# A change to a kernel

A Trainium2 kernel in raw Bass. Each change is traced through the code before it is run; then its result is given, and at the end why.

## The inputs

The reference program's inputs, by name, type and shape:

~~~text
x: float32 [3125, 64]
src: int32 [53125]
dst: int32 [53125]
edge_attr_8: float32 [53125, 8]
L0_gnn_Wq: float32 [64, 64]
L0_gnn_bq: float32 [64]
L0_gnn_Wk: float32 [64, 64]
L0_gnn_bk: float32 [64]
L0_gnn_Wv: float32 [64, 64]
L0_gnn_bv: float32 [64]
L0_gnn_Wo: float32 [64, 64]
L0_gnn_bo: float32 [64]
L1_gnn_W_P_w: float32 [64, 128]
L1_gnn_W_P_b: float32 [128]
L1_gnn_W_pos: float32 [1, 128]
L1_gnn_qT: float32 [2, 128, 128]
L1_gnn_kT: float32 [2, 128, 128]
L1_gnn_vT: float32 [2, 128, 128]
L1_gnn_ln_scale: float32 [2, 128]
L1_gnn_ln_bias: float32 [2, 128]
L1_gnn_inv_w: float32 [128, 64]
L1_gnn_inv_b: float32 [64]
~~~

## The kernel

This version passes the check below. Parts that the changes do not touch are left out, as marked.

~~~python
from contextlib import ExitStack
import concourse.bass as bass
from concourse import mybir
P = 128
N = 3125
E = 53125
D0, H0 = 64, 8
DM, H1 = 128, 4
LAYERS = 2
NB = -(-N // P)
NPAD = NB * P
TG = 4
SLOTS = 4
RING = 10
HI = 32
W0P = 2 + H0
VW0 = D0 + H0
PB = 512 // VW0
BIG = 1.0e38
CB = 4
EC = -(-E // P)
TAIL = E - (EC - 1) * P
EG = 4
NEG = EC // EG
QUAD = 4
NQ = NEG // QUAD
T = 440
NG = T // TG
BC = 8
FAR = -1000
EARLY, BESIDE, BETWEEN = 96, 1, 8
PC = EC // 4
C = -(-NB // CB)
OWN = [(c, range(c * CB, min(c * CB + CB, NB))) for c in range(C)]
FIRST = [OWN[C - 1]] + OWN[:C - 1]
assert NB % CB == 1 and N % P and EC % (EG * QUAD) == 0 and NPAD - N < P
assert T * P + P > E + NB * (P - 1) and T % BC == 0 and BC % TG == 0
assert EC % 4 == 0 and EARLY <= PC and EARLY + NQ * BESIDE + BETWEEN < EC
def build(nc, x, src, dst, edge_attr, wq, bq, wk, bk, wv, bv, wo, bo, wp, wpb, wpos, qT, kT, vT,
          ln_scale, ln_bias, inv_w, inv_b, out):
    f32, i32, f16, bf16 = mybir.dt.float32, mybir.dt.int32, mybir.dt.float16, mybir.dt.bfloat16
    ALU = mybir.AluOpType
    ACT = mybir.ActivationFunctionType
    AX = mybir.AxisListType
    ds = bass.ds
    ctx = ExitStack()
    with ctx:
        def sb(name, shape, dt=f32):
            return ctx.enter_context(nc.sbuf_tensor(name, shape, dt))
        def dram(name, shape, dt=f32):
            return nc.dram_tensor(name, shape, dt, kind="Internal").ap()
        def sem(name):
            return ctx.enter_context(nc.semaphore(name))
        def sems(name, n):
            return [sem(f"{name}{k}") for k in range(n)]
        sorted_d = dram("sorted_d", [P * T, W0P])
        grouped_d = dram("grouped_d", [P * T, 2], i32)
        segT0_d = dram("segT0_d", [T, P], bf16)
        segT1_d = dram("segT1_d", [T, P], bf16)
        kv0_d = dram("kv0_d", [NPAD, 2 * D0])
        kv1_d = [dram(f"kv1_{l}_d", [NPAD, 2 * DM]) for l in range(LAYERS)]
        ident = sb("ident", [P, P])
        ident16 = sb("ident16", [P, P], f16)
        below = sb("below", [P, P])
        above = sb("above", [P, P])
        after = sb("after", [P, P])
# ... lines 67 to 70 left out
        node = sb("node", [P, 1])
        S0 = sb("S0", [P, T, W0P])
        rows0 = sb("rows0", [P, EC], i32)
        gate0 = sb("gate0", [P, T + 1])
        blk_bc = gate0[:, 0:T]
        seg0 = sb("seg0", [P, T])
        tiles = sb("tiles", [P, T], i32)
        blk0, off0, blk1 = tiles[0:1, :], tiles[32:33, :], tiles[64:65, :]
        span0 = sb("span0", [1, HI], i32)
        pay1 = sb("pay1", [P, EC, 2], i32)
        rows1 = sb("rows1", [P, EC], i32)
        S1 = sb("S1", [P, T, 2], i32)
        seg1 = gate0[:, 0:T]
        arena = sb("arena", [P, T * D0 + 256])
        work = sb("work", [P, 5632])
        def taker(tensor, taken):
            at = [taken]
            def take(*shape, dt=f32):
                size = 1
                for n in shape:
                    size *= n
                words = size if dt in (f32, i32) else -(-size // 2)
                ap = tensor[:, at[0]:at[0] + words]
                at[0] += words
                if dt is not f32:
                    ap = ap.bitcast(dt)[:, 0:size]
                if len(shape) == 2:
                    ap = ap.rearrange("p (a b) -> p a b", a=shape[0])
                if len(shape) == 3:
                    ap = ap.rearrange("p (a b c) -> p a b c", a=shape[0], b=shape[1])
                return ap
            return take
        take = taker(arena, 18944)
        src1, dst1 = take(EC, dt=i32), take(EC, dt=i32)
        digit_i = take(EC, dt=i32)
        khi = take(EC, dt=f16)
        klo, keyc = take(EC), take(EC)
        A16 = take(2, EG, HI, dt=f16)
        B16 = take(2, EG, P, dt=f16)
        AT = take(2, EG, P)[0:HI]
# ... lines 111 to 115 left out
        place, ratio, lane, over = (take(QUAD * EG) for _ in range(4))
        lane_i = take(QUAD * EG, dt=i32)
        cnt, incl, seed = take(P)[0:HI], take(P)[0:HI], take(P)[0:HI]
        look = take(4)[0:HI]
        tiles_i = take(2, dt=i32)[0:HI, 0:1]
        tiles_f, ends0 = (take(1)[0:HI] for _ in range(2))
        ge0 = take(T)[0:HI]
# ... lines 123 to 132 left out
        place_f = take(EC)
        blk_i, place1, hi1, lo1 = (take(EC, dt=i32) for _ in range(4))
        blk_f = take(EC, dt=f16)
        tot1, cnt1, end1, base1, ge1 = take(NB), take(NB), take(NB), take(NB), take(T)[0:NB]
        cnt1_i = take(NB, dt=i32)
        sel1, endp1 = take(NB)[0:NB], take(2)[0:NB, 0:1]
        values = arena[:, 0:T * D0].rearrange("p (t c) -> p t c", c=D0)
# ... lines 140 to 146 left out
        hs, sq = take(NB, D0), take(NB, D0)
        more_kv = [take(TG, 2 * DM) for _ in range(RING - SLOTS)]
        diff = work[:, 0:P]
        take = taker(work, 0)
        RT = take(2, TG * P)
# ... lines 152 to 171 left out
        eps = sb("eps", [P, 1])
        kv = sb("kv", [P, SLOTS, TG, 2 * DM])
        ring = [kv[:, n, :, :] for n in range(SLOTS)] + more_kv
        kv_flat = kv[:, :, :, :].rearrange("p a b c -> p (a b c)")
        hT = kv_flat[0:D0 + 2, 0:NPAD]
        fwd = kv_flat[:, 0:(H0 + 1) * (T + 2)].rearrange("p (h t) -> p h t", h=H0 + 1)
        R = sb("R", [P, SLOTS, TG, P])
# ... lines 179 to 184 left out
        CH = NB * H0 // 2
# ... lines 186 to 191 left out
        PS = ctx.enter_context(nc.psum_tensor("PS", [P, 8 * 512], f32))
# ... lines 193 to 237 left out
        s_w = sem("s_w")
        s_zero = sem("s_zero")
        s_var = sem("s_var")
        s_std = sem("s_std")
# ... lines 242 to 302 left out
        s_add = sem("s_add")
        s_kv0 = sems("s_kv0_", SLOTS)
        s_kv1 = sems("s_kv1_", RING)
        s_segb0 = sems("s_segb0_", 4)
        s_segb1 = sems("s_segb1_", 4)
        vcount = [0]
        def vstep(ins):
            vcount[0] += 1
            ins.then_inc(s_v, 1)
            nc.vector.wait_ge(s_v, vcount[0])
        def since(eng, semaphore, value):
            if value > 0:
                eng.wait_ge(semaphore, value)
        H = banks[0][0:HI, 0:P]
        KEYS = [banks[2 + n][:, 0:P] for n in range(2)]
        LOOK = [banks[4 + n][:, 0:P] for n in range(2)]
        ATP = banks[6].bitcast(f16)[0:HI, 0:EG * P].rearrange("p (j e) -> p j e", j=EG)
        MORE = [banks[n][:, 0:QUAD * EG * 3].rearrange("p (c k) -> p c k", k=3) for n in (1, 7)]
        STARTS = banks[7][0:HI, 0:1]
        BLOCKS0 = banks[7][:, 0:T]
        SPAN = banks[6][0:1, 0:HI]
        COUNTS, BEFORE = banks[7][:, 0:NB], banks[7][:, 32:32 + NB]
        BLOCKS1 = banks[7][:, 0:T]
        def loads_sync(sp):
# ... lines 327 to 337 left out
            sp.wait_ge(s_pat, 1)
            sp.dma_start(sorted_d.rearrange("(p t) w -> p t w", p=P), S0[:, :, :]).then_inc(s_fill, 16)
            sp.dma_start(grouped_d.rearrange("(p t) w -> p t w", p=P), S1[:, :, :]).then_inc(s_fill, 16)
        def sorted_sync(sp):
            sp.wait_ge(s_sc0, 16 * EC)
            sp.wait_ge(s_tab0, 16 * C)
            sp.dma_start(S0[:, :, :], sorted_d.rearrange("(p t) w -> p t w", p=P)).then_inc(s_S, 16)
        iota_h = iota16[:, 0:HI].unsqueeze(1).to_broadcast([P, EG, HI])
        def onehots(g, b):
            cols = slice(g * EG, g * EG + EG)
            nc.vector.tensor_tensor(A16[:, b, :, :], iota_h, khi[:, cols].unsqueeze(2).to_broadcast([P, EG, HI]),
                                    ALU.is_equal)
            for j in range(EG):
                done = nc.vector.tensor_scalar(B16[:, b, j, :], iota16[:, :], klo[:, g * EG + j:g * EG + j + 1],
                                               None, ALU.is_equal)
            done.then_inc(s_oh, 1)
        def keys_vector(dve):
            dve.wait_ge(s_ends, 64)
            vstep(nc.vector.tensor_scalar(digit_i, dst1, 7, None, ALU.logical_shift_right))
            vstep(nc.vector.tensor_copy(khi, digit_i))
            vstep(nc.vector.tensor_scalar(digit_i, dst1, P - 1, None, ALU.bitwise_and))
            vstep(nc.vector.tensor_copy(klo, digit_i))
            nc.vector.tensor_scalar(keyc, dst1, -2048.0, None, ALU.add).then_inc(s_key, 1)
            dve.wait_ge(s_key, 1)
            dve.wait_ge(s_fill, 32)
            nc.vector.tensor_scalar(S0[:, 0:EC, 0:1], dst1.unsqueeze(2), 1.0, None, ALU.add)
            nc.vector.tensor_copy(S0[:, 0:EC, 1:2].bitcast(i32), src1.unsqueeze(2)).then_inc(s_pay, 1)
        def sort_vector(dve):
            for g in range(NEG):
# ... lines 367 to 439 left out
        def sort_tensor(pe):
            nc.tensor.matmul(H, zeros16[:, 0:HI], zeros16, start=True, stop=True, skip_group_check=True)
            def count(b, j):
                return nc.tensor.matmul(H, A16[:, b, j, :], B16[:, b, j, :], start=False,
                                        stop=True, skip_group_check=True)
            for g in range(NEG):
# ... lines 446 to 454 left out
            def transposes(g, b):
                pe.wait_ge(s_oh, NEG + g + 1)
                since(pe, s_ats, g)
                for j in range(EG):
                    done = nc.tensor.transpose(ATP[:, j, :], A16[:, b, j, :], ident16[:, :])
                done.then_inc(s_at, 1)
# ... lines 461 to 489 left out
        def payload_scalar(act):
            act.wait_ge(s_attr, 32)
            act.wait_ge(s_fill, 32)
            nc.scalar.copy(S0[:, 0:EC - 1, 2:W0P], attr[:, 0:EC - 1, :])
            nc.scalar.copy(S0[0:TAIL, EC - 1, 2:W0P], attr[0:TAIL, EC - 1, :]).then_inc(s_pay, 1)
            act.wait_ge(s_pay, 1)
        def sort_scalar(act):
            act.wait_ge(s_key, 1)
            def diagonal(c):
                nc.scalar.activation(diag[:, c % (2 * EG), :], ident16[:, :], ACT.Copy,
                                     scale=keyc[:, c:c + 1]).then_inc(s_diag, 1)
            def transposed(g, b):
                act.wait_ge(s_at, g + 1)
                nc.scalar.copy(AT[:, b, :, :], ATP).then_inc(s_ats, 1)
            def table(n, slot):
                act.wait_ge(s_h, n)
                nc.scalar.copy(Hs[:, slot, :], H).then_inc(s_hs, 1)
# ... lines 507 to 522 left out
        def scatter0_gpsimd(gp, q):
            gp.wait_ge(s_row, q + 1)
            for c in range(q * QUAD * EG, (q + 1) * QUAD * EG):
                n = P if c < EC - 1 else TAIL
                gp.indirect_dma_start(
                    out=sorted_d, out_offset=bass.IndirectOffsetOnAxis(ap=rows0[0:n, c:c + 1], axis=0),
                    in_=S0[0:n, c, :], in_offset=None).then_inc(s_sc0, 16)
        def scatter1_gpsimd(gp, columns):
            for t in columns:
                n = P if t < EC - 1 else TAIL
                if t % PC == 0:
                    gp.wait_ge(s_row1, t // PC + 1)
                gp.indirect_dma_start(
                    out=grouped_d, out_offset=bass.IndirectOffsetOnAxis(ap=rows1[0:n, t:t + 1], axis=0),
                    in_=pay1[0:n, t, :], in_offset=None).then_inc(s_sc1, 16)
        def scatters_gpsimd(gp):
            gp.wait_ge(s_fill, 32)
            scatter1_gpsimd(gp, range(EARLY))
            gp.wait_ge(s_pay, 2)
            at = EARLY
            for q in range(NQ):
                scatter0_gpsimd(gp, q)
                scatter1_gpsimd(gp, range(at, at + BESIDE))
                at += BESIDE
            scatter1_gpsimd(gp, range(at, at + BETWEEN))
        def group_vector(dve):
            vstep(nc.vector.tensor_scalar(blk_i, src1, 7, None, ALU.logical_shift_right))
            vstep(nc.vector.tensor_copy(blk_f, blk_i))
            nc.vector.tensor_scalar(pay1[:, :, 0:1], src1.unsqueeze(2), P - 1, None, ALU.bitwise_and)
            nc.vector.tensor_copy(pay1[:, :, 1:2], dst1.unsqueeze(2))
            nc.vector.memset(ones1, 1.0)
            dve.wait_ge(s_tp, C)
            for b in range(NB):
                done = nc.vector.tensor_scalar(A1[:, b, :], blk_f, float(b), None, ALU.is_equal, ALU.add,
                                               accum_out=tot1[:, b:b + 1])
            done.then_inc(s_tot1, 1)
            dve.wait_ge(s_cnt1, 1)
            vstep(nc.vector.tensor_scalar(cnt1_i, COUNTS, float(P - 1), None, ALU.add))
            vstep(nc.vector.tensor_scalar(cnt1_i, cnt1_i, 7, None, ALU.logical_shift_right))
            vstep(nc.vector.tensor_copy(cnt1, cnt1_i))
            vstep(nc.vector.tensor_tensor_scan(end1, ones[:, 0:NB], cnt1, 0.0, ALU.mult, ALU.add))
            vstep(nc.vector.tensor_tensor(base1, end1, cnt1, ALU.subtract))
            vstep(nc.vector.scalar_tensor_tensor(base1, base1, float(P), BEFORE, ALU.mult, ALU.add))
            vstep(nc.vector.tensor_scalar(base1, base1, -1.0, None, ALU.add))
            vstep(nc.vector.scalar_tensor_tensor(sel1, end1[0:NB, :], 1.0, ident[0:NB, 0:NB], ALU.mult,
                                                 ALU.mult, accum_out=endp1))
            nc.vector.tensor_scalar(ge1, iota_t[0:NB, :], endp1, None, ALU.is_ge).then_inc(s_ge1, 1)
            for n in range(2 * NB + 1):
                group_step(dve, 0, n)
            dve.wait_ge(s_blk1, 1)
            vstep(nc.vector.tensor_scalar(blk1, BLOCKS1[64:65, :], float(NB - 1), None, ALU.min))
        def group_step(dve, k, n):
            cols = slice(k * PC, (k + 1) * PC)
            if n < NB:
                if n == 0:
                    since(dve, s_row1, k)
                    if k == 0:
                        dve.wait_ge(s_tot1, 1)
                nc.vector.tensor_tensor_scan(M1[:, n, :], ones1[:, cols], A1[:, n, cols], base1[:, n:n + 1],
                                             ALU.mult, ALU.add).then_inc(s_scan1, 1)
            elif n < 2 * NB:
                b = n - NB
                if b == 0:
                    dve.wait_ge(s_scan1, (k + 1) * NB)
                    vstep(nc.vector.tensor_copy(base1, M1[:, :, PC - 1]))
                nc.vector.tensor_tensor(M1[:, b, :], M1[:, b, :], A1[:, b, cols], ALU.mult).then_inc(s_place1, 1)
            else:
                dve.wait_ge(s_place1, (k + 1) * NB)
                vstep(nc.vector.tensor_reduce(place_f[:, cols], M1.rearrange("p b t -> p t b"), AX.X, ALU.add))
                vstep(nc.vector.tensor_copy(place1[:, cols], place_f[:, cols]))
                vstep(nc.vector.tensor_scalar(hi1[:, cols], place1[:, cols], 7, None, ALU.logical_shift_right))
                vstep(nc.vector.tensor_scalar(lo1[:, cols], place1[:, cols], P - 1, None, ALU.bitwise_and))
                nc.vector.scalar_tensor_tensor(rows1[:, cols], lo1[:, cols], float(T), hi1[:, cols], ALU.mult,
                                               ALU.add).then_inc(s_row1, 1)
        def group_tensor(pe):
            pe.wait_ge(s_tot1, 1)
            nc.tensor.matmul(COUNTS, ones[:, :], tot1, start=True, stop=True)
            nc.tensor.matmul(BEFORE, above[:, :], tot1, start=True, stop=True).then_inc(s_cnt1, 1)
            pe.wait_ge(s_ge1, 1)
            nc.tensor.matmul(BLOCKS1, ones[0:NB, :], ge1, start=True, stop=True).then_inc(s_blk1, 1)
        s_g = sem("s_g")
        gcount = [0]
        def gstep(ins):
            gcount[0] += 1
            ins.then_inc(s_g, 1)
            nc.gpsimd.wait_ge(s_g, gcount[0])
        def constants_gpsimd(gp):
            kw = dict(allow_small_or_imprecise_dtypes=True)
            nc.gpsimd.memset(src1[:, EC - 1:EC], NPAD)
            nc.gpsimd.memset(dst1[:, EC - 1:EC], NPAD).then_inc(s_tail, 1)
            nc.gpsimd.memset(xs[:, NB - 1:NB, :], 0.0).then_inc(s_zero, 1)
            nc.gpsimd.iota(diff, [[1, P]], base=0, channel_multiplier=-1, **kw)
            nc.gpsimd.iota(iota[:, :], [[1, P]], base=0, channel_multiplier=0, **kw)
            nc.gpsimd.iota(iota16[:, :], [[1, P]], base=0, channel_multiplier=0, **kw)
            nc.gpsimd.iota(iota_t, [[1, T]], base=0, channel_multiplier=0, **kw).then_inc(s_const, 1)
            nc.gpsimd.memset(eps[:, :], 1e-6).then_inc(s_zero, 1)
            nc.gpsimd.memset(S1[:, :, 0:1], FAR)
            nc.gpsimd.memset(S1[:, :, 1:2], 0)
            gstep(nc.gpsimd.memset(S0[:, :, :], 0.0))
            nc.gpsimd.memset(S0[:, :, 0:1], float(FAR)).then_inc(s_pat, 1)
        def constants_vector(dve):
            nc.vector.memset(ones[:, :], 1.0)
            nc.vector.memset(ones16[:, :], 1.0)
            nc.vector.memset(zeros16, 0.0)
            dve.wait_ge(s_const, 1)
            nc.vector.tensor_scalar(ident[:, :], diff, 0.0, None, ALU.is_equal)
            nc.vector.tensor_scalar(ident16[:, :], diff, 0.0, None, ALU.is_equal)
            nc.vector.tensor_scalar(below[:, :], diff, 0.0, None, ALU.is_lt)
            nc.vector.tensor_scalar(after[:, :], diff, 1.0, None, ALU.is_equal)
            nc.vector.tensor_scalar(node[:, :], diff[:, 0:1], -1.0, None, ALU.mult)
            nc.vector.tensor_scalar(above[:, :], diff, 0.0, None, ALU.is_gt).then_inc(s_mask, 1)
            dve.wait_ge(s_mask, 1)
        def load_weights(sp):
            def w(dst_ap, src_ap):
                sp.dma_start(dst_ap, src_ap).then_inc(s_w, 16)
                wcount[0] += 16
            rowv = lambda a: a.rearrange("(o n) -> o n", o=1)
            col = lambda a: a.rearrange("(n o) -> n o", o=1)
            for n, (m, v) in enumerate(((wq, bq), (wk, bk), (wv, bv))):
                w(W0[0:D0, n * D0:(n + 1) * D0], m)
                w(W0[D0:D0 + 1, n * D0:(n + 1) * D0], rowv(v))
            w(Wo[0:D0, :], wo)
            w(Wo[D0:D0 + 1, :], rowv(bo))
            w(Wp[0:D0, :], wp)
            w(Wp[D0:D0 + 1, :], rowv(wpb))
            w(Wp[D0 + 1:D0 + 2, :], wpos)
            for l in range(LAYERS):
                for n, m in enumerate((qT, kT, vT)):
                    w(W1[:, l, n, :], m[l])
                w(lns[:, l:l + 1], col(ln_scale[l]))
                w(lnb[:, l:l + 1], col(ln_bias[l]))
            w(lns_bc[:, :], ln_scale[0].partition_broadcast(P))
            w(lnb_bc[:, :], ln_bias[0].partition_broadcast(P))
            w(invw[:, :], inv_w)
            w(invb[:, :], inv_b.partition_broadcast(P))
        wcount = [0]
        def load_x(sp):
            sp.wait_ge(s_zero, 1)
            full = (NB - 1) * P
            sp.dma_start(xs[:, 0:NB - 1, :], x[0:full].rearrange("(b p) c -> p b c", p=P)).then_inc(s_x, 16)
            sp.dma_start(xs[0:N - full, NB - 1, :], x[full:N]).then_inc(s_x, 16)
        def norm_vector(dve, n, dev_h, dev_sq):
            if n == 0:
                vstep(nc.vector.memset(hT[D0:D0 + 2, :], 1.0))
            vstep(nc.vector.tensor_reduce(mean[:, :], xs[:, :, :], AX.X, ALU.add))
            vstep(nc.vector.tensor_scalar(mean[:, :], mean[:, :], 1.0 / D0, None, ALU.mult))
            vstep(nc.vector.tensor_tensor(dev_h, xs[:, :, :],
                                          mean[:, :].unsqueeze(2).to_broadcast([P, NB, D0]), ALU.subtract))
            vstep(nc.vector.tensor_tensor(dev_sq, dev_h, dev_h, ALU.mult))
            vstep(nc.vector.tensor_reduce(var[:, :], dev_sq, AX.X, ALU.add))
            nc.vector.tensor_scalar(var[:, :], var[:, :], 1.0 / D0, 1e-5, ALU.mult, ALU.add).then_inc(s_var, 1)
            dve.wait_ge(s_std, n + 1)
            vstep(nc.vector.reciprocal(var[:, :], var[:, :]))
            vstep(nc.vector.tensor_tensor(dev_h, dev_h,
                                          var[:, :].unsqueeze(2).to_broadcast([P, NB, D0]), ALU.mult))
            nc.vector.tensor_scalar(dev_h, dev_h, 0.0, None, ALU.max).then_inc(s_hn, 1)
        def norm_scalar(act, n):
            act.wait_ge(s_var, n + 1)
            nc.scalar.activation(var[:, :], var[:, :], ACT.Sqrt).then_inc(s_std, 1)
        def turned_scalar(act, n):
            for c, own in OWN:
                act.wait_ge(s_tp, n * C + c + 1)
                nc.scalar.copy(hT[0:D0, c * CB * P:(own[-1] + 1) * P],
                               banks[c][0:D0, 0:len(own) * P]).then_inc(s_ts, 1)
        def turned_tensor(pe, n, rows_h):
            pe.wait_ge(s_hn, n + 1)
            for c, own in OWN:
                for b in own:
                    done = nc.tensor.transpose(banks[c][0:D0, (b % CB) * P:(b % CB + 1) * P], rows_h[:, b, :],
                                               ident[:, :])
                done.then_inc(s_tp, 1)
            pe.wait_ge(s_ts, (n + 1) * C)
        def project0_tensor(pe):
            pe.wait_ge(s_w, wcount[0])
            for b in range(NB):
                since(pe, s_pjs, b - 3)
                nc.tensor.matmul(banks[b % 4][:, 0:3 * D0], hT[0:D0 + 1, b * P:(b + 1) * P], W0[:, :], start=True,
                                 stop=True).then_inc(s_pj, 1)
        def project0_scalar(act):
            for b in range(NB):
                act.wait_ge(s_pj, b + 1)
                nc.scalar.copy(q0[:, b, :], banks[b % 4][:, 0:D0])
                nc.scalar.copy(kvst[:, b, :], banks[b % 4][:, D0:3 * D0]).then_inc(s_pjs, 1)
        def tables0_sync(sp):
            for c, own in OWN:
                sp.wait_ge(s_pjs, own[-1] + 1)
                sp.dma_start(kv0_d[own[0] * P:(own[-1] + 1) * P].rearrange("(b p) c -> p b c", p=P),
                             kvst[:, own[0]:own[-1] + 1, :]).then_inc(s_tab0, 16)
        def gather0_gpsimd(gp):
            gp.wait_ge(s_tab0, 16 * C)
            gp.wait_ge(s_S, 16)
            for g in range(NG):
                since(gp, s_prod0, g - SLOTS + 1)
                since(gp, s_vc, g - SLOTS + 1)
                for j in range(TG):
                    t = g * TG + j
                    gp.indirect_dma_start(
                        out=kv[:, g % SLOTS, j, 0:2 * D0], out_offset=None, in_=kv0_d,
                        in_offset=bass.IndirectOffsetOnAxis(ap=S0[:, t, 1:2].bitcast(i32), axis=0)
                    ).then_inc(s_kv0[g % SLOTS], 16)
        def seg0_vector(dve):
            dve.wait_ge(s_S, 16)
            nodes = S0[:, :, 0:1].rearrange("p t w -> p (t w)")
            nc.vector.tensor_tensor(seg0[:, :], nodes, blk_bc, ALU.subtract).then_inc(s_seg0, 1)
            dve.wait_ge(s_seg0, 1)
            vstep(nc.vector.tensor_tensor(gate0[:, 1:T], nodes[:, 1:T], nodes[:, 0:T - 1], ALU.is_equal))
            nc.vector.memset(gate0[:, 0:1], -BIG)
            nc.vector.memset(gate0[:, T:T + 1], -BIG)
            nc.vector.tensor_scalar(gate0[:, 1:T], gate0[:, 1:T], 2 * BIG, -BIG, ALU.mult, ALU.add).then_inc(s_gate, 1)
            dve.wait_ge(s_t0, 1)
            nc.vector.tensor_copy(segT, banks[7][0:T // 4, :].rearrange("p (a e) -> p a e", a=4)).then_inc(s_t0s, 1)
        def seg_tensor(pe, seg, ready, turned):
            pe.wait_ge(ready, 1)
            n = T // 4
            for a in range(4):
                done = nc.tensor.transpose(banks[7][0:n, a * P:(a + 1) * P], seg[:, a * n:(a + 1) * n],
                                           ident[:, :])
            done.then_inc(turned, 1)
        def seg0_sync(sp):
            sp.wait_ge(s_t0s, 1)
            sp.dma_start(segT0_d.rearrange("(a p) e -> p a e", a=4), segT).then_inc(s_t0d, 16)
            sp.wait_ge(s_t0d, 16)
        def spread0_sync(sp):
            for u in range(T // BC):
                since(sp, s_RT0, (u - 3) * (BC // TG))
                sp.dma_start(segb[:, u % 4, :], segT0_d[u * BC:(u + 1) * BC, :].rearrange("t e -> (t e)")
                             .partition_broadcast(P)).then_inc(s_segb0[u % 4], 16)
        def a_vector(dve):
            def one_hot_t(g):
                u = g // (BC // TG)
                dve.wait_ge(s_segb0[u % 4], 16 * (u // 4 + 1))
                since(dve, s_qe0, g - 1)
                at = (g % (BC // TG)) * TG * P
                nc.vector.tensor_scalar(RT[:, g % 2, :], segb[:, u % 4, at:at + TG * P], node[:, 0:1], None,
                                        ALU.is_equal).then_inc(s_RT0, 1)
            one_hot_t(0)
            dve.wait_ge(s_span, 1)
            load_spans()
            for g in range(NG):
                if g + 1 < NG:
                    one_hot_t(g + 1)
                dve.wait_ge(s_kv0[g % SLOTS], 16 * TG * (g // SLOTS + 1))
                dve.wait_ge(s_qe0, g + 1)
                since(dve, s_red0, g - 1)
                nc.vector.tensor_tensor(prod[:, g % 2, :, 0:D0], kv[:, g % SLOTS, :, 0:D0],
                                        banks[g % 2][:, 0:TG * D0].rearrange("p (j c) -> p j c", j=TG),
                                        ALU.mult).then_inc(s_prod0, 1)
                dve.wait_ge(s_prod0, g + 1)
                since(dve, s_lg0, g - 1)
                nc.vector.tensor_reduce(red[:, g % 2, :].rearrange("p (j h) -> p j h", j=TG),
                                        prod[:, g % 2, :, 0:D0].rearrange("p j (h d) -> p j h d", h=H0),
                                        AX.X, ALU.add).then_inc(s_red0, 1)
                dve.wait_ge(s_red0, g + 1)
                at = S0[:, g * TG:(g + 1) * TG, 2:W0P]
                nc.vector.scalar_tensor_tensor(
                    at, red[:, g % 2, :].rearrange("p (j h) -> p j h", j=TG), (D0 // H0) ** -0.5, at,
                    ALU.mult, ALU.add).then_inc(s_lg0, 1)
        def load_tensor(table, g, most):
            _, got = nc.values_load_multi_w_load_instructions(
                table[:, g * TG:(g + 1) * TG], min_val=0, max_val=most, engines=[mybir.EngineType.PE])
            return got
        def a_tensor(pe):
            table = q0[:, :, :].rearrange("p b c -> p (b c)")
            for g in range(NG):
                blocks = load_tensor(blk0, g, NB - 1)
                pe.wait_ge(s_RT0, g + 1)
                since(pe, s_prod0, g - 1)
                for j in range(TG):
                    done = nc.tensor.matmul(banks[g % 2][:, j * D0:(j + 1) * D0], RT[:, g % 2, j * P:(j + 1) * P],
                                            table[:, ds(blocks[j] * D0, D0)], start=True, stop=True)
                done.then_inc(s_qe0, 1)
        def a_scalar(act):
            for g in range(NG):
                act.wait_ge(s_kv0[g % SLOTS], 16 * TG * (g // SLOTS + 1))
                nc.scalar.copy(values[:, g * TG:(g + 1) * TG, :], kv[:, g % SLOTS, :, D0:2 * D0]).then_inc(s_vc, 1)
        LGT = S0[:, :, 2:W0P].rearrange("p t h -> p h t")
        places0 = []
        def load_spans():
            _, got = nc.values_load_multi_w_load_instructions(
                span0[0:1, 0:NB + 1], min_val=0, max_val=T, engines=[mybir.EngineType.DVE])
            places0.extend(got)
        def runs(source_f, source_b):
            for h in range(H0):
                nc.vector.tensor_tensor_scan(fwd[:, h, 1:T + 1], gate0[:, 0:T], source_f[:, h, :], -BIG, ALU.min,
                                             ALU.max)
                done = nc.vector.tensor_tensor_scan(bwd[:, h, T:0:-1], gate0[:, T:0:-1], source_b[:, h, ::-1], -BIG,
                                                    ALU.min, ALU.max)
            vstep(done)
        def max_vector(dve):
# ... lines 812 to 816 left out
            done.then_inc(s_clear0, 1)
            nodes = S0[:, :, 0:1].rearrange("p t w -> p w t")
            for line in (fwd, bwd):
                nc.vector.tensor_copy(line[:, H0:H0 + 1, 1:T + 1], nodes)
# ... lines 821 to 868 left out
            def turn(bank, pair):
                for n, rows_h in enumerate(pair):
                    flat = rows_h[:, 0:H0, :].rearrange("p h b -> p (h b)")
                    for k in range(2):
                        done = nc.tensor.transpose(bank[0:CH, (n * 2 + k) * P:(n * 2 + k + 1) * P],
                                                   flat[:, k * CH:(k + 1) * CH], ident[:, :])
                return done
# ... lines 876 to 884 left out
        def max_scalar(act):
            for n in range(2):
                act.wait_ge(s_turn, n + 1)
                nc.scalar.copy(lines[:, 2 * n:2 * n + 2, :, :],
                               banks[(7, 4)[n]][0:CH, :].rearrange("p (k a e) -> p k a e", k=2, a=2)
                               ).then_inc(s_lines, 1)
            act.wait_ge(s_shift, 1)
            at = S0[:, :, 2:W0P]
            nc.scalar.activation(at, at, ACT.Exp).then_inc(s_ex, 1)
            act.wait_ge(s_ex, 1)
        def b_vector(dve):
            dve.wait_ge(s_ex, 1)
            for g in range(NG):
                since(dve, s_sum0, g - SLOTS + 1)
                for j in range(TG):
                    t = g * TG + j
                    done = nc.vector.tensor_scalar(R[:, g % SLOTS, j, :], iota[:, :], seg0[:, t:t + 1], None,
                                                   ALU.is_equal)
                done.then_inc(s_R0, 1)
                since(dve, s_sum0, g - 1)
                nc.vector.tensor_tensor(
                    vw0[:, g % 2, :, 0:D0].rearrange("p j (h d) -> p j h d", h=H0),
                    values[:, g * TG:(g + 1) * TG, :].rearrange("p j (h d) -> p j h d", h=H0),
                    S0[:, g * TG:(g + 1) * TG, 2:W0P].unsqueeze(3).to_broadcast([P, TG, H0, D0 // H0]),
                    ALU.mult).then_inc(s_vw0, 1)
        def b_scalar(act):
            for g in range(NG):
                since(act, s_sum0, g - 1)
                nc.scalar.copy(vw0[:, g % 2, :, D0:VW0], S0[:, g * TG:(g + 1) * TG, 2:W0P]).then_inc(s_wb, 1)
        def b_tensor(pe):
            pe.wait_ge(s_clear0, 1)
            for g in range(NG):
                places = load_tensor(off0, g, 4 * 512 - VW0)
                pe.wait_ge(s_R0, g + 1)
                pe.wait_ge(s_vw0, g + 1)
                pe.wait_ge(s_wb, g + 1)
                for j in range(TG):
                    done = nc.tensor.matmul(PS[:, ds(places[j], VW0)], R[:, g % SLOTS, j, :], vw0[:, g % 2, j, :],
                                            start=False, stop=True, skip_group_check=True)
                done.then_inc(s_sum0, 1)
        PARTS = [(banks[n][:, 0:(min(n * PB + PB, NB) - n * PB) * VW0].rearrange("p (b c) -> p b c", c=VW0),
# ... lines 926 to 946 left out
        def out_tensor(pe):
            for g in range(4):
                for b in range(g * 7, min(g * 7 + 7, NB)):
                    done = nc.tensor.matmul(banks[g][:, (b % 7) * D0:(b % 7 + 1) * D0],
                                            hT[0:D0 + 1, b * P:(b + 1) * P], Wo[:, :], start=True, stop=True)
                done.then_inc(s_o, 1)
        def seg1_vector(dve):
            dve.wait_ge(s_S1, 16)
            nc.vector.tensor_copy(seg1, S1[:, :, 0:1].rearrange("p t w -> p (t w)")).then_inc(s_seg1, 1)
            dve.wait_ge(s_t1, 1)
            nc.vector.tensor_copy(segT, banks[7][0:T // 4, :].rearrange("p (a e) -> p a e", a=4)).then_inc(s_t1s, 1)
        def seg1_sync(sp):
            sp.wait_ge(s_sc1, 16 * EC)
            sp.dma_start(S1[:, :, :], grouped_d.rearrange("(p t) w -> p t w", p=P)).then_inc(s_S1, 16)
            sp.wait_ge(s_t1s, 1)
            sp.dma_start(segT1_d.rearrange("(a p) e -> p a e", a=4), segT).then_inc(s_t1d, 16)
            sp.wait_ge(s_t1d, 16)
        def spread1_sync(sp, l, parts):
            for u in parts:
                n = u + l * (T // BC)
                if n >= 4:
                    sp.wait_ge(s_RT1, (n - 3) * (BC // TG))
                sp.dma_start(segb[:, n % 4, :], segT1_d[u * BC:(u + 1) * BC, :].rearrange("t e -> (t e)")
                             .partition_broadcast(P)).then_inc(s_segb1[n % 4], 16)
        def tables1_sync(sp, l):
            ready = l * NB
            for c, own in (FIRST if l else OWN):
                ready += len(own)
                sp.wait_ge(s_qkv, ready)
                sp.dma_start(kv1_d[l][own[0] * P:(own[-1] + 1) * P].rearrange("(b p) c -> p b c", p=P),
                             qkv[:, own[0]:own[-1] + 1, DM:3 * DM]).then_inc(s_tab1, 16)
        def embed_tensor(pe):
            for c, own in OWN:
                w = len(own) * P
                lo = c * CB * P
                since(pe, s_eTs, c - 1)
                nc.tensor.matmul(banks[c % 2][:, 0:w], Wp[:, :], hT[:, lo:lo + w], start=True,
                                 stop=True).then_inc(s_eT, 1)
                since(pe, s_en, c - 1)
                for b in own:
                    done = nc.tensor.matmul(banks[2 + c % 2][:, (b % CB) * DM:(b % CB + 1) * DM],
                                            hT[:, b * P:(b + 1) * P], Wp[:, :], start=True, stop=True)
                done.then_inc(s_emb, 1)
                project1_tensor(pe, 0, c, own)
        def project1_tensor(pe, l, c, own):
            pe.wait_ge(s_eTs, l * C + c + 1)
            for b in own:
                n = l * NB + b
                since(pe, s_qkv, n - 1)
                nc.tensor.matmul(banks[6 + n % 2][:, 0:3 * DM],
                                 embT[:, c % 2, (b % CB) * P:(b % CB + 1) * P],
                                 W1[:, l, :, :].rearrange("p a n -> p (a n)"), start=True,
                                 stop=True).then_inc(s_pq, 1)
        def project1_scalar(act, l, c, own):
            for b in own:
                n = l * NB + b
                act.wait_ge(s_pq, n + 1)
                nc.scalar.copy(qkv[:, b, :], banks[6 + n % 2][:, 0:3 * DM]).then_inc(s_qkv, 1)
        def embed_scalar(act):
            for c, own in OWN:
                w = len(own) * P
                act.wait_ge(s_eT, c + 1)
                if c >= 2:
                    act.wait_ge(s_pq, OWN[c - 2][1][-1] + 1)
                nc.scalar.copy(embT[:, c % 2, 0:w], banks[c % 2][:, 0:w]).then_inc(s_eTs, 1)
                project1_scalar(act, 0, c, own)
        def embed_vector(dve):
            for c, own in OWN:
                dve.wait_ge(s_emb, c + 1)
                nc.vector.tensor_copy(emb[:, own[0]:own[-1] + 1, :],
                                      banks[2 + c % 2][:, 0:len(own) * DM].rearrange("p (b c) -> p b c", c=DM)
                                      ).then_inc(s_en, 1)
        NUM = PS[:, 0:NB * DM].rearrange("p (b c) -> p b c", c=DM)
        rden1 = rden[:, :, :].rearrange("p b h -> p (b h)")[:, 0:NB * H1]
        rden1_h = rden1.rearrange("p (b h) -> p b h", h=H1)
        DEN = PS[:, NB * DM:NB * (DM + H1)]
        def clear_vector(dve, l):
            dve.wait_ge(s_qkv, (l + 1) * NB)
            for n in range(7):
                done = nc.vector.memset(banks[n], 0.0)
            done.then_inc(s_clear, 1)
        def gather1_gpsimd(gp, l):
            if l == 0:
                gp.wait_ge(s_S1, 16)
            gp.wait_ge(s_tab1, 16 * C * (l + 1))
            for g in range(NG):
                n = l * NG + g
                s = n % RING
                since(gp, s_vw1, n - RING + 1)
                for j in range(TG):
                    t = g * TG + j
                    gp.indirect_dma_start(
                        out=ring[s][:, j, :], out_offset=None, in_=kv1_d[l],
                        in_offset=bass.IndirectOffsetOnAxis(ap=S1[:, t, 1:2], axis=0)).then_inc(s_kv1[s], 16)
        def c_vector(dve, l):
            def one_hot_t(g):
                n = l * NG + g
                if g % (BC // TG) == 0:
                    u = n // (BC // TG)
                    dve.wait_ge(s_segb1[u % 4], 16 * (u // 4 + 1))
                since(dve, s_qe1, n - 1)
                at = (g % (BC // TG)) * TG * P
                nc.vector.tensor_scalar(RT[:, g % 2, :], segb[:, (n // (BC // TG)) % 4, at:at + TG * P],
                                        node[:, 0:1], None, ALU.is_equal).then_inc(s_RT1, 1)
            def logits(g):
                n = l * NG + g
                s = n % RING
                dve.wait_ge(s_kv1[s], 16 * TG * (n // RING + 1))
                dve.wait_ge(s_qe1, n + 1)
                nc.vector.tensor_tensor(prod[:, g % 2, :, :], ring[s][:, :, 0:DM],
                                        banks[7].rearrange("p (j c) -> p j c", j=TG),
                                        ALU.mult).then_inc(s_prod1, 1)
                dve.wait_ge(s_prod1, n + 1)
                since(dve, s_exp1, n - 1)
                nc.vector.tensor_reduce(red[:, g % 2, 0:TG * H1].rearrange("p (j h) -> p j h", j=TG),
                                        prod[:, g % 2, :, :].rearrange("p j (h d) -> p j h d", h=H1),
                                        AX.X, ALU.add).then_inc(s_red1, 1)
                dve.wait_ge(s_red1, n + 1)
                nc.vector.tensor_scalar(red[:, g % 2, 0:TG * H1], red[:, g % 2, 0:TG * H1], -10.0, 10.0,
                                        ALU.max, ALU.min).then_inc(s_clip1, 1)
            def weigh(g):
                n = l * NG + g
                s = n % RING
                dve.wait_ge(s_exp1, n + 1)
                since(dve, s_sum1, n - 2)
                nc.vector.tensor_tensor(
                    vw[:, n % 3, :, :].rearrange("p j (h d) -> p j h d", h=H1),
                    ring[s][:, :, DM:2 * DM].rearrange("p j (h d) -> p j h d", h=H1),
                    wts[:, n % 3, :, :].unsqueeze(3).to_broadcast([P, TG, H1, DM // H1]),
                    ALU.mult).then_inc(s_vw1, 1)
            one_hot_t(0)
            for g in range(NG):
                if g + 1 < NG:
                    one_hot_t(g + 1)
                logits(g)
                if g > 0:
                    weigh(g - 1)
            weigh(NG - 1)
        def c_scalar(act, l):
            def one_hot(g):
                n = l * NG + g
                s = n % SLOTS
                since(act, s_sum1, n - SLOTS + 1)
                for j in range(TG):
                    t = g * TG + j
                    done = nc.scalar.activation(R[:, s, j, :], iota[:, :], ACT.Abs, scale=-1.0,
                                                bias=seg1[:, t:t + 1])
                done.then_inc(s_dist1, 1)
                act.wait_ge(s_dist1, n + 1)
                nc.scalar.activation(R[:, s, :, :], R[:, s, :, :], ACT.Relu, scale=-1.0,
                                     bias=ones[:, 0:1]).then_inc(s_R1, 1)
            if l == 0:
                act.wait_ge(s_seg1, 1)
            one_hot(0)
            for g in range(NG):
                n = l * NG + g
                if g + 1 < NG:
                    one_hot(g + 1)
                act.wait_ge(s_clip1, n + 1)
                since(act, s_sum1, n - 2)
                nc.scalar.activation(wts[:, n % 3, :, :].rearrange("p j h -> p (j h)"),
                                     red[:, g % 2, 0:TG * H1], ACT.Exp).then_inc(s_exp1, 1)
        def c_tensor(pe, l):
            blocks = [None] * 3
            def load(g):
                _, blocks[g % 3] = nc.values_load_multi_w_load_instructions(
                    blk1[:, g * TG:(g + 1) * TG], min_val=0, max_val=NB - 1,
                    engines=[mybir.EngineType.PE])
            def expand(g):
                n = l * NG + g
                pe.wait_ge(s_RT1, n + 1)
                since(pe, s_prod1, n)
                table = qkv.rearrange("p b c -> p (b c)")
                for j in range(TG):
                    done = nc.tensor.matmul(banks[7][:, j * DM:(j + 1) * DM], RT[:, g % 2, j * P:(j + 1) * P],
                                            table[:, ds(blocks[g % 3][j] * (3 * DM), DM)], start=True, stop=True)
                done.then_inc(s_qe1, 1)
            def sums(g):
                n = l * NG + g
                s = n % SLOTS
                pe.wait_ge(s_R1, n + 1)
                pe.wait_ge(s_vw1, n + 1)
                for j in range(TG):
                    nc.tensor.matmul(PS[:, ds(blocks[g % 3][j] * DM, DM)], R[:, s, j, :], vw[:, n % 3, j, :],
                                     start=False, stop=True, skip_group_check=True)
                    done = nc.tensor.matmul(PS[:, ds(blocks[g % 3][j] * H1 + NB * DM, H1)], R[:, s, j, :],
                                            wts[:, n % 3, j, :], start=False, stop=True, skip_group_check=True)
                done.then_inc(s_sum1, 1)
            pe.wait_ge(s_clear, l + 1)
# ... lines 1136 to 1163 left out
            def norm(i, c, own):
                lo, hi = own[0], own[-1] + 1
                dve.wait_ge(s_std1, l * C + i + 1)
                vstep(nc.vector.reciprocal(var[:, lo:hi], var[:, lo:hi]))
                nc.vector.tensor_tensor(res[:, lo:hi, :], res[:, lo:hi, :],
                                        var[:, lo:hi].unsqueeze(2).to_broadcast([P, hi - lo, DM]),
                                        ALU.mult).then_inc(s_y, 1)
            def output(i, c, own):
                lo, hi = own[0], own[-1] + 1
                dve.wait_ge(s_fin, i + 1)
                nc.vector.tensor_tensor(xs[:, lo:hi, :], xs[:, lo:hi, :],
                                        banks[6 + i % 2][:, 0:(hi - lo) * D0].rearrange("p (b c) -> p b c", c=D0),
                                        ALU.add).then_inc(s_add, 1)
# ... lines 1177 to 1193 left out
            def std(i, c, own):
                lo, hi = own[0], own[-1] + 1
                act.wait_ge(s_var1, l * C + i + 1)
                nc.scalar.activation(var[:, lo:hi], var[:, lo:hi], ACT.Sqrt, scale=1.0 / DM,
                                     bias=eps[:, 0:1]).then_inc(s_std1, 1)
# ... lines 1199 to 1247 left out
        def _(sp):
# ... lines 1249 to 1267 left out
            sp.wait_ge(s_out, 16 * C)
        @block.gpsimd
        def _(gp):
            constants_gpsimd(gp)
            scatters_gpsimd(gp)
            gather0_gpsimd(gp)
            scatter1_gpsimd(gp, range(EARLY + NQ * BESIDE + BETWEEN, EC))
            for l in range(LAYERS):
                gather1_gpsimd(gp, l)
# ... lines 1277 to 1319 left out
        def _(pe):
            pe.wait_ge(s_mask, 1)
            pe.wait_ge(s_zero, 2)
            turned_tensor(pe, 0, hs_early)
            project0_tensor(pe)
# ... lines 1325 to 1340 left out
_INS = ['x', 'src', 'dst', 'edge_attr_8', 'L0_gnn_Wq', 'L0_gnn_bq', 'L0_gnn_Wk', 'L0_gnn_bk', 'L0_gnn_Wv',
# ... lines 1342 to 1344 left out
def kernel(**inputs):
# ... lines 1346 to 1348 left out
    from concourse.bass_utils import run_bass_kernel_spmd as _run
    nc = _bacc.Bacc("TRN2", target_bir_lowering=False, num_devices=1)
    arrays, args = {}, []
    for name in _INS:
        a = _np.ascontiguousarray(inputs[name])
        arrays[f"in_{name}_dram"] = a
        args.append(nc.dram_tensor(f"in_{name}_dram", a.shape, _mybir.dt.from_np(a.dtype), kind="ExternalInput").ap())
    args.append(nc.dram_tensor("out_0_dram", (N, D0), _mybir.dt.from_np(_np.dtype("float32")),
                               kind="ExternalOutput").ap())
    build(nc, *args)
    r = _run(nc, [arrays], core_ids=[0])
    return r.results[0]["out_0_dram"]
~~~

## The check

Each version is built for the chip and then run in the instruction-level simulator with its race detector on. The run must end, and the outputs must be finite and agree with the reference within bounds. A version can fail by a data race, a semaphore race, a deadlock, NaN or inf, wrong values, a read of memory that it has not written, or a refusal by the build. The simulator fills memory that was never written with NaN and refuses most reads of bytes that still belong to an earlier tile. The race detector takes semaphore waits and drains, with what follows from them, as order. Queue order serves between TensorE's matmuls and transposes, except in the row-tile case below; on another engine it does not order a compute instruction's write after an earlier compute instruction's read, whatever the distance. It also counts as data races, when nothing orders them, two engines on one PSUM bank and 32-partition quadrant, reads included; two matmuls from different row tiles of one tiling mode into one bank and quadrant; and two Pool instructions in which different Q7 cores both read or both write the same 16 partitions, the cores being counted from each operand's start partition. A wait on an engine's compute instruction covers its earlier compute instructions. Most reads of SBUF or PSUM bytes last written under another tensor's name are refused, padding included.

## Change 1, to the kernel above

~~~diff
--- before.py
+++ after.py
@@ -610,6 +610,7 @@
             kw = dict(allow_small_or_imprecise_dtypes=True)
             nc.gpsimd.memset(src1[:, EC - 1:EC], NPAD)
             nc.gpsimd.memset(dst1[:, EC - 1:EC], NPAD).then_inc(s_tail, 1)
+            nc.gpsimd.memset(kv[:, :, :, :], 0.0)
             nc.gpsimd.memset(xs[:, NB - 1:NB, :], 0.0).then_inc(s_zero, 1)
             nc.gpsimd.iota(diff, [[1, P]], base=0, channel_multiplier=-1, **kw)
             nc.gpsimd.iota(iota[:, :], [[1, P]], base=0, channel_multiplier=0, **kw)
@@ -617,8 +618,9 @@
             nc.gpsimd.iota(iota_t, [[1, T]], base=0, channel_multiplier=0, **kw).then_inc(s_const, 1)
             nc.gpsimd.memset(eps[:, :], 1e-6).then_inc(s_zero, 1)
             nc.gpsimd.memset(S1[:, :, 0:1], FAR)
-            nc.gpsimd.memset(S1[:, :, 1:2], 0)
+            nc.gpsimd.memset(S1[:, :, 1:2], NPAD)
             gstep(nc.gpsimd.memset(S0[:, :, :], 0.0))
+            nc.gpsimd.memset(S0[:, :, 1:2].bitcast(i32), NPAD)
             nc.gpsimd.memset(S0[:, :, 0:1], float(FAR)).then_inc(s_pat, 1)
         def constants_vector(dve):
             nc.vector.memset(ones[:, :], 1.0)
@@ -663,6 +665,7 @@
             sp.dma_start(xs[0:N - full, NB - 1, :], x[full:N]).then_inc(s_x, 16)
         def norm_vector(dve, n, dev_h, dev_sq):
             if n == 0:
+                dve.wait_ge(s_zero, 1)
                 vstep(nc.vector.memset(hT[D0:D0 + 2, :], 1.0))
             vstep(nc.vector.tensor_reduce(mean[:, :], xs[:, :, :], AX.X, ALU.add))
             vstep(nc.vector.tensor_scalar(mean[:, :], mean[:, :], 1.0 / D0, None, ALU.mult))
@@ -718,8 +721,8 @@
                     t = g * TG + j
                     gp.indirect_dma_start(
                         out=kv[:, g % SLOTS, j, 0:2 * D0], out_offset=None, in_=kv0_d,
-                        in_offset=bass.IndirectOffsetOnAxis(ap=S0[:, t, 1:2].bitcast(i32), axis=0)
-                    ).then_inc(s_kv0[g % SLOTS], 16)
+                        in_offset=bass.IndirectOffsetOnAxis(ap=S0[:, t, 1:2].bitcast(i32), axis=0),
+                        bounds_check=NPAD - 1, oob_is_err=False).then_inc(s_kv0[g % SLOTS], 16)
         def seg0_vector(dve):
             dve.wait_ge(s_S, 16)
             nodes = S0[:, :, 0:1].rearrange("p t w -> p (t w)")
@@ -1037,7 +1040,8 @@
                     t = g * TG + j
                     gp.indirect_dma_start(
                         out=ring[s][:, j, :], out_offset=None, in_=kv1_d[l],
-                        in_offset=bass.IndirectOffsetOnAxis(ap=S1[:, t, 1:2], axis=0)).then_inc(s_kv1[s], 16)
+                        in_offset=bass.IndirectOffsetOnAxis(ap=S1[:, t, 1:2], axis=0),
+                        bounds_check=NPAD - 1, oob_is_err=False).then_inc(s_kv1[s], 16)
         def c_vector(dve, l):
             def one_hot_t(g):
                 n = l * NG + g
~~~

### Trace

1. The hunks, in order.
   - `constants_gpsimd` gains a Pool memset of all of `kv` (16 KiB per partition) before the `xs` memset that increments `s_zero`.
   - The `S1` index fill changes from 0 to NPAD = 25*128 = 3200. `S0` column 1 gets an int NPAD fill between the zero fill and the FAR fill.
   - `norm_vector` gains `dve.wait_ge(s_zero, 1)` when n == 0.
   - `gather0_gpsimd` and `gather1_gpsimd` gain `bounds_check=NPAD - 1, oob_is_err=False`. Padding rows with index 3200 are now skipped, and `kv` or `ring[s]` keeps its old bytes there.

2. Does the `S0` fill keep its order? `gstep(nc.gpsimd.memset(S0[:, :, :], 0.0))` waits on `s_g`, so both column writes follow the zero fill. Columns 0 and 1 are disjoint. `s_pat` sits on the FAR memset and covers the earlier Pool instructions, and SP waits for it before `sorted_d` and `grouped_d` are filled. Both new values are int32 in 4-byte SBUF words, which Pool may write. `keys_vector` overwrites column 1 only after `s_fill` reaches 32.

3. Do real edges stay in bounds? `kv0_d` and `kv1_d` have 3200 rows, so real indices up to 3124 pass the 3199 check. EC = 416, and the last scatter column writes only TAIL = 53125 - 53120 = 5 rows. Index 3200 therefore marks only the 56320 - 53125 = 3195 padding slots.

4. Is the `kv` memset ordered before the other users of `kv`? The first printed one is `memset(hT[D0:D0 + 2, :], 1.0)` on Vector, now behind `s_zero >= 1`. That increment is on the `xs` memset, after the `kv` memset, so the wait covers it. The second `s_zero` increment (eps) is later on the same queue. `turned_scalar` writes `hT` after `s_tp`, and PE waited for `s_zero` 2. `gather0` follows `s_tab0`, which follows those projections. No printed access to `kv` precedes the wait; the early part of `loads_sync` is left out.

5. Can the new wait deadlock? The Pool memsets leading to `s_zero` wait for nothing, so it closes.

6. What do skipped rows hold in stage A? g = 0 uses slot 0, g = 4 uses slot 0 again, g = 109 uses slot 1. Before a slot's first gather its bytes are memset zeros or `hT` numbers, both under `kv`; later they are earlier gathered rows. A skipped row has segment FAR minus a block base, so its one-hot column in `RT` is zero and the expanded query is 0. Finite K times 0 gives 0, as a gathered row did. `values` gets finite stale numbers, and `R` built from `seg0` is zero there, so the sum is unaffected.

7. Do skipped DMAs still feed the waits? Counts remain 16*TG = 64 per slot use. The increment belongs to the DMA, and the Trainium skill's DMA page says completion posts the full 16; it does not describe a DMA with every row skipped.

8. Layer 1 uses ten ring slots. Slots 0 to 3 are in `kv`, which meanwhile held `fwd`. Its scans give max(min(gate, state), source), between about -1e38 and the logits, all finite. K times query 0 is 0; the clip leaves 0, Exp gives 1. V at -1e38 times 1 stays finite, and the `R` lane is zero because the segment is FAR. So 0 times finite is 0.

9. Slots 4 to 9 are `more_kv`, which the new memset does not reach. With about 2125 edges per block on average, tile 16 may have padding lanes, so g = 4, slot 4 may keep whatever the arena held. Who wrote it? `more_kv` is taken from `arena`, at an offset set in left-out lines. `a_scalar` writes `values[:, g * TG:(g + 1) * TG, :]` for g = 0..109, words 0 to 28159 of 28416, on all 128 partitions, with finite floats. Later views there share the name `arena`. Only the last 256 words escape this printed write; whether `more_kv` reaches them is not shown, so no fault follows.

10. Are layer 1's reuses sound? For n = 10 and n = 219 a skipped lane keeps an earlier finite row. `since(gp, s_vw1, n - RING + 1)` still guards the slot, and the destination access pattern is unchanged.

11. Forecast: a pass. The riskiest access is the first read of skipped lanes in `more_kv`; the whole-range `values` write closes it for all but 256 words. The remaining doubts are that offset and the left-out early users of `kv`. If it fails, the likeliest route is NaN or an unwritten read there.

Verdict before the run: it passes the check (chance of passing: 73 in 100).

### Result

The version passed the check. It also gave the right result on a Trainium2 chip.

## Why change 1 passed

A near version produced NaN or inf:

~~~text
NonfiniteError: kv has 1600 nan elements, 4.8828125%
~~~

From that version to this one:

~~~diff
--- before.py
+++ after.py
@@ -611,4 +611,5 @@
             nc.gpsimd.memset(src1[:, EC - 1:EC], NPAD)
             nc.gpsimd.memset(dst1[:, EC - 1:EC], NPAD).then_inc(s_tail, 1)
+            nc.gpsimd.memset(kv[:, :, :, :], 0.0)
             nc.gpsimd.memset(xs[:, NB - 1:NB, :], 0.0).then_inc(s_zero, 1)
             nc.gpsimd.iota(diff, [[1, P]], base=0, channel_multiplier=-1, **kw)
@@ -665,4 +666,5 @@
         def norm_vector(dve, n, dev_h, dev_sq):
             if n == 0:
+                dve.wait_ge(s_zero, 1)
                 vstep(nc.vector.memset(hT[D0:D0 + 2, :], 1.0))
             vstep(nc.vector.tensor_reduce(mean[:, :], xs[:, :, :], AX.X, ALU.add))
~~~

The riskiest place is the first gather into each of `kv`'s four slots. Padding rows now carry index NPAD = 3200. `bounds_check=NPAD - 1, oob_is_err=False` skips them, so those lanes keep whatever `kv` held. Before the gathers, `hT` reaches only partitions 0 to 65 and words 0 to 3199 of 4096.

The near version lacks `nc.gpsimd.memset(kv[:, :, :, :], 0.0)` and its wait. Its message counts 1600 NaN at 4.8828125%, so the read had 32768 elements = 128 * TG * D0. That is a stage-A read of one quarter of a slot: K in `a_vector` or V in `a_scalar` (the message names neither). 1600 / 64 = 25 skipped lanes over the read's TG tiles, likely high lanes.

The rule comes from the check: memory never written holds NaN. With zeros or old finite rows, the FAR segment makes the one-hot column zero, and 0 times finite is 0.

`dve.wait_ge(s_zero, 1)` places Vector's `hT` write after the Pool memset, since the increment sits on the following `xs` memset. Dropping that wait alone was not run, and it may be redundant: `load_x` issues the `xs` DMAs only after `s_zero`, and `norm_vector` reads `xs` with no printed wait on `s_x`, so a wait on `s_x` in left-out lines presumably already orders the two writes. Layer 1's slots 4 to 9 lie outside `kv`; their offset is in left-out lines, and the pass settles them in the simulator.

The trace in hindsight. Step 6 decided it: "Before a slot's first gather its bytes are memset zeros or `hT` numbers"; step 4 supplied the order. The near run confirms that place. Recounted: 53120, 5, 3195, 64 increments per slot use, words 0 to 28159 of 28416 all hold. Step 9 rested on an assumed even 2125 edges per block and on the unseen `more_kv` offset, and step 11 ranked that doubt first although the demonstrated danger was `kv` itself. Step 4 left early users of `kv` in `loads_sync` open. The pass settles both doubts for this input, and that DMAs with skipped rows still meet their waits, step 7's point.

To carry over. When a gather is changed to skip out-of-range rows, check who writes every lane of each destination slot before its first trip, and that this initial write is ordered before other users of the same buffer; a zero one-hot cancels only finite leftovers.
